# A change to a kernel

A Trainium2 kernel in Tile. Each change is traced through the code before it is run; then its result is given, and at the end why.

## The kernel

This version passes the check below. Parts that the changes do not touch are left out, as marked.

~~~python
import math
from contextlib import ExitStack
import concourse.bass as bass
import concourse.tile as tile
from concourse import mybir
from concourse._compat import with_exitstack
from concourse.masks import make_identity
F32 = mybir.dt.float32
BF16 = mybir.dt.bfloat16
I32 = mybir.dt.int32
AF = mybir.ActivationFunctionType
ALU = mybir.AluOpType
AX = mybir.AxisListType
PSUM = bass.MemoryType.PSUM
DRAM = bass.MemoryType.DRAM
P = 128
GN = 4
GE = 4
AHEAD = 3
TE = 18
UE = 9
EPS = 1e-5
SLOPE = 0.2
TOP_K = 2
CAPACITY_FACTOR = 1.25
@with_exitstack
def gnn_ffn_kernel(ctx: ExitStack, tc: tile.TileContext, x, src, dst, W, att_src, att_dst, bias,
                   g_gamma, g_beta, Wr, br, W1, b1, W2, b2, f_gamma, f_beta, out):
    nc = tc.nc
    N, D = x.shape
# ... lines 31 to 33 left out
    NX, _, F = W1.shape
    KD = D // P
    KF = F // P
    KH = HC // P
    C1 = C + 1
    MW = H * C1
    TW = MW + H
    NT = -(-N // P)
    NA = (NT + 1) * P
    groups = [list(range(t, min(t + GN, NT))) for t in range(0, NT, GN)]
    def rows(t):
        return min(P, N - t * P)
    ctx.enter_context(tc.manual_schedule())
    keep = ctx.enter_context(tc.tile_pool(name="keep", bufs=1))
    dram = ctx.enter_context(tc.tile_pool(name="dram", bufs=1, space=DRAM))
# ... lines 49 to 54 stand in the diff
        full = [t for t in ts if rows(t) == P]
        got = []
        if full:
            a = t2d[full[0] * P:(full[-1] + 1) * P, 0:w]
            got.append((P, 0, len(full), a.rearrange("(c p) d -> p c d", p=P)))
        if len(full) < len(ts):
            t = ts[-1]
            a = t2d[t * P:t * P + rows(t), 0:w]
            got.append((rows(t), len(full), len(ts), a.rearrange("(c p) d -> p c d", c=1)))
        return got
    def spans(ts):
        full = [t for t in ts if rows(t) == P]
        got = [(P, 0, len(full))] if full else []
        if len(full) < len(ts):
            got.append((rows(ts[-1]), len(full), len(ts)))
        return got
    def across(v, n):
        return bass.AP(tensor=v.tensor, offset=v.offset, ap=[[0, P], [1, n]])
    first = ExitStack()
    once = first.enter_context(tc.tile_pool(name="once", bufs=1))
    early = ExitStack()
    pa1 = early.enter_context(tc.tile_pool(name="pa1", bufs=1))
    W_sb = pa1.tile([P, KD, HC], F32, name="W_sb")
    nc.scalar.dma_start(W_sb, W.rearrange("(k p) f -> p k f", p=P))
    att_c = pa1.tile([P, 2, KH], F32, name="att_c")
    for s, att in enumerate((att_src, att_dst)):
        with nc.allow_non_contiguous_dma(reason="one value of each row"):
            nc.scalar.dma_start(att_c[:, s, :], bass.AP(tensor=att.tensor, offset=att.offset,
                                                        ap=[[1, P], [P, KH]]))
    def load_rows(pool, name, of, ts, bufs):
        got = pool.tile([P, GN, D], F32, name=name, bufs=bufs)
        for r, c0, c1, a in node_rows(of, ts, D):
            nc.sync.dma_start(got[:r, c0:c1, :], a)
        return got
    pa = early.enter_context(tc.tile_pool(name="pa", bufs=3))
    xg = {i: load_rows(pa, "xa", x, ts, 5) for i, ts in enumerate(groups[:4])}
# ... lines 91 to 94 left out
    FAR = 2 * N + 2 * P
    drow_i = pa1.tile([P, CE], I32, name="drow_i")
    nc.gpsimd.memset(drow_i, FAR)
    at = 0
# ... lines 99 to 109 left out
    with nc.allow_non_contiguous_dma(reason="one target of each row"):
        for col, at, row0, n in ((0, 0, 0, NC_), (1, CE - 1, 0, NC_ - 1), (1, E - 1, NC_ - 1, 1),
                                 (2, CE, 0, NC_ - 1), (3, CE - 1, 0, NC_ - 1)):
# ... lines 113 to 116 left out
    vec = {}
    for name, v in (("bias", bias), ("gg", g_gamma), ("gb", g_beta), ("fg", f_gamma), ("fb", f_beta)):
        vec[name] = keep.tile([P, D], F32, name=f"v_{name}")
        nc.sync.dma_start(vec[name], across(v, D))
    Wr_sb = keep.tile([P, KD, NX], F32, name="Wr_sb")
# ... lines 122 to 128 left out
    ident = keep.tile([P, P], F32, name="ident")
    make_identity(nc, ident)
# ... lines 131 to 146 left out
    w1s = keep.tile([P, TOP_K, KD, F], F32, name="w1s")
    w2s = keep.tile([P, TOP_K, KF, D], F32, name="w2s")
    b1c = keep.tile([P, KF, TOP_K], F32, name="b1c")
    b2c = keep.tile([P, KD, TOP_K], F32, name="b2c")
    chosen = keep.tile([1, TOP_K + 1, NX], F32, name="chosen")
    def moments(pool, mv, ts, get):
        bn = pool.tile([P, GN, 6], F32, name="bn")
        for j, t in enumerate(ts):
            r = rows(t)
            nc.vector.bn_stats(bn[:r, j, :], get(j, r))
            nc.vector.bn_aggr(mv[:r, j, :], bn[:r, j, :])
    def inverse_std(pool, rstd, mv, ts):
        std = pool.tile([P, GN], F32, name="std")
        for r, c0, c1 in spans(ts):
            nc.scalar.activation(std[:r, c0:c1], mv[:r, c0:c1, 1], AF.Sqrt, bias=eps[:r])
            nc.vector.reciprocal(rstd[:r, c0:c1], std[:r, c0:c1])
    def norm_stats(pool, mv, rstd, ts, get):
        moments(pool, mv, ts, get)
        inverse_std(pool, rstd, mv, ts)
# ... lines 166 to 170 left out
    nc.vector.tensor_scalar(prow, pcol, 1.0, None, op0=ALU.add)
    nc.gpsimd.tensor_copy(t3_all[:, :, 6 * H], prow.to_broadcast([P, NT]))
    psa = early.enter_context(tc.tile_pool(name="psa", bufs=2, space=PSUM))
# ... lines 174 to 179 left out
    for k in range(KH):
        pw = psa.tile([P, 2, D], F32, name="pT")
        for d in range(KD):
            nc.tensor.transpose(pw[:, 0, d * P:(d + 1) * P], W_sb[:, d, k * P:(k + 1) * P], ident)
        nc.vector.tensor_copy(WT[:, k, :], pw[:, 0, :])
    WE = pa1.tile([P, KD, HC + 2 * H], F32, name="WE")
    nc.vector.tensor_copy(WE[:, :, :HC], W_sb)
    for d in range(KD):
        pw = psa.tile([P, 2, D], F32, name="pT")
# ... lines 189 to 195 left out
    def row_stats(q):
        if q >= len(pairs):
            return
        g, ts = q // PG, groups[q // PG]
        if q % PG == 0:
            if g not in xg:
                xg[g] = load_rows(pa, "xa", x, ts, 5)
            stats[g] = (pa.tile([P, GN, 2], F32, name="mv"), pa.tile([P, GN], F32, name="rstd"),
                        pa.tile([P, GN, 6], F32, name="bn"))
        mv, rstd, bn = stats[g]
        for t in pairs[q]:
            r, j = rows(t), t % GN
            nc.vector.bn_stats(bn[:r, j, :], xg[g][:r, j, :])
            nc.vector.bn_aggr(mv[:r, j, :], bn[:r, j, :])
        if pairs[q][-1] == ts[-1]:
            inverse_std(pa, rstd, mv, ts)
    def normed(q):
# ... lines 213 to 215 left out
        mv, rstd, _ = stats[g]
        xns[q] = pa.tile([P, 2, D], F32, name="xn")
        for i, t in enumerate(pairs[q]):
            r, j = rows(t), t % GN
            nc.vector.tensor_scalar(xns[q][:r, i, :], xg[g][:r, j, :], mv[:r, j, 0:1],
                                    rstd[:r, j:j + 1], op0=ALU.subtract, op1=ALU.mult)
        if pairs[q][-1] == groups[g][-1]:
            del stats[g], xg[g]
            if g + 4 < len(groups):
                xg[g + 4] = load_rows(pa, "xa", x, groups[g + 4], 5)
    def transposed(q):
        if q >= len(pairs):
            return
        pT = psa.tile([P, 2, D], F32, name="pT")
        xn = xns.pop(q)
        for i, t in enumerate(pairs[q]):
            r = rows(t)
            for d in range(KD):
                nc.tensor.transpose(pT[:, i, d * P:d * P + r], xn[:r, i, d * P:(d + 1) * P],
                                    ident[:r, :r])
        xTs[q] = pa.tile([P, 2, KD, P], F32, name="xT")
        pv = pT.rearrange("p i (d q) -> p i d q", d=KD)
        for r, c0, c1 in spans(pairs[q]):
            nc.scalar.copy(xTs[q][:, c0:c1, :, :r], pv[:, c0:c1, :, :r])
    def products(q):
        g, ts = q // PG, groups[q // PG]
# ... lines 242 to 245 left out
        xT = xTs.pop(q)
        for i, t in enumerate(pairs[q]):
            r = rows(t)
            for d in range(KD):
                nc.tensor.matmul(ph[:r, i, :HC + 2 * H], xT[:, i, d, :r], WE[:, d, :],
                                 start=(d == 0), stop=(d == KD - 1))
        t0 = pairs[q][0]
        j0 = t0 % GN
        for r, c0, c1 in spans(pairs[q]):
# ... lines 255 to 258 left out
        if pairs[q][-1] == ts[-1]:
            for r, c0, c1 in spans(ts):
# ... lines 261 to 264 left out
            for r, c0, c1, a in node_rows(table, ts, TW):
                nc.sync.dma_start(a, tb[:r, c0:c1, :])
            del tbs[g]
    def target_values(t0, t1):
        n = t1 - t0
        tg = tg_all[:, t0:t1, :]
        z = pa.tile([P, n, H], F32, name="z", bufs=1)
        nc.vector.tensor_copy(tg[:, :, :H], ad_all[:, t0:t1, H:])
        nc.vector.tensor_add(z, ad_all[:, t0:t1, :H], ad_all[:, t0:t1, H:])
        nc.vector.scalar_tensor_tensor(tg[:, :, H:], z, SLOPE, z, op0=ALU.mult, op1=ALU.max)
        left = tg
        for i in range(3):
            part = t3_all[:, t0:t1, 2 * H * i:2 * H * (i + 1)]
            nc.vector.tensor_copy(part, left)
            if i < 2:
                rest = pa.tile([P, n, 2 * H], F32, name=f"rest{i}", bufs=1)
                nc.vector.tensor_sub(rest, left, part)
                left = rest
    def tables(others):
# ... lines 284 to 291 left out
        for q in range(steps):
# ... lines 293 to 296 left out
            next(others, None)
# ... lines 298 to 301 left out
        for _ in others:
            pass
        target_values(done, NT)
    stat = keep.tile([P, NT, 3], F32, name="stat")
    mean = keep.tile([1, D], F32, name="mean")
    sm0 = keep.tile([1, D + 1], F32, name="sm0")
    def node_tiles(pool, ts, *sources):
        a = [pool.tile([P, GN, MW], F32, name=f"a{i}") for i in range(len(sources))]
        for a_s, a_d in zip(a, sources):
            for r, c0, c1, a_r in node_rows(a_d, ts, MW):
                nc.sync.dma_start(a_s[:r, c0:c1, :], a_r)
        xc = pool.tile([P, GN, D + 1], F32, name="xc")
# ... lines 314 to 320 stand in the diff
            av = a0[:r, c0:c1, :].rearrange("p t (h c) -> p t h c", h=H)
            nc.vector.tensor_scalar(den[:r, c0:c1, :], av[:, :, :, C], 1e-16, None, op0=ALU.add)
            nc.vector.reciprocal(den[:r, c0:c1, :], den[:r, c0:c1, :])
        yield
        o = (pool1 or pool).tile([P, GN, D], F32, name="o")
        ob = (pool1 or pool).tile([P, GN, D], F32, name="ob")
        for r, c0, c1 in spans(ts):
            n = c1 - c0
            av = a0[:r, c0:c1, :].rearrange("p t (h c) -> p t h c", h=H)
            nc.vector.tensor_tensor(
                o[:r, c0:c1, :].rearrange("p t (h c) -> p t h c", h=H), av[:, :, :, :C],
                den[:r, c0:c1, :, None].to_broadcast([r, n, H, C]), ALU.mult)
            nc.vector.tensor_add(ob[:r, c0:c1, :], o[:r, c0:c1, :],
                                 vec["bias"][:r, None, :].to_broadcast([r, n, D]))
        yield
        mv = pool.tile([P, GN, 2], F32, name="mvc")
        moments(pool, mv, ts, lambda j, r: ob[:r, j, :])
# ... lines 338 to 340 left out
        inverse_std(pool, rstd, mv, ts)
        for r, c0, c1 in spans(ts):
            nc.vector.scalar_tensor_tensor(off[:r, c0:c1], mv[:r, c0:c1, 0], -1.0,
                                           rstd[:r, c0:c1], op0=ALU.mult, op1=ALU.mult)
        for j, t in enumerate(ts):
            r = rows(t)
            nc.scalar.activation(o[:r, j, :], ob[:r, j, :], AF.Identity, bias=off[:r, j:j + 1],
                                 scale=rstd[:r, j:j + 1])
        yield
        for r, c0, c1 in spans(ts):
            n = c1 - c0
            nc.vector.tensor_mul(ob[:r, c0:c1, :], o[:r, c0:c1, :],
                                 vec["gg"][:r, None, :].to_broadcast([r, n, D]))
            nc.vector.tensor_add(o[:r, c0:c1, :], ob[:r, c0:c1, :],
                                 vec["gb"][:r, None, :].to_broadcast([r, n, D]))
        yield
        mv2 = pool.tile([P, GN, 2], F32, name="mv2")
        for r, c0, c1 in spans(ts):
            nc.vector.scalar_tensor_tensor(
                xc[:r, c0:c1, :D], o[:r, c0:c1, :], 0.0, xc[:r, c0:c1, :D],
                op0=ALU.max, op1=ALU.add)
        moments(pool, mv2, ts, lambda j, r: xc[:r, j, :D])
        yield
        rstd2 = pool.tile([P, GN], F32, name="rstd2")
        inverse_std(pool, rstd2, mv2, ts)
        for r, c0, c1 in spans(ts):
            nc.vector.tensor_copy(stat[:r, t0 + c0:t0 + c1, 0], mv2[:r, c0:c1, 0])
            nc.vector.tensor_copy(stat[:r, t0 + c0:t0 + c1, 1], rstd2[:r, c0:c1])
            nc.vector.tensor_copy(xc[:r, c0:c1, D], mv2[:r, c0:c1, 0])
            nc.vector.scalar_tensor_tensor(stat[:r, t0 + c0:t0 + c1, 2], mv2[:r, c0:c1, 0], -1.0,
# ... lines 371 to 380 stand in the diff
        for d in range(KD):
            nc.tensor.matmul(p[:, d:d + 1], m[:, d * P:(d + 1) * P], ones_r[:, 0:1],
                             start=True, stop=True)
        yield
        mean_c = pool.tile([P, KD], F32, name=f"mean_c{name}")
        nc.vector.tensor_copy(mean_c, p[:, :KD])
        yield
        p_lg = p[:1, KD:KD + NX]
        for d in range(KD):
            nc.tensor.matmul(p_lg, mean_c[:, d:d + 1], Wr_sb[:, d, :],
                             start=(d == 0), stop=(d == KD - 1))
# ... lines 392 to 395 left out
    def best(pool, v, oh, name):
        vj = v[:, None, :].to_broadcast([1, NX, NX])
        ve = v[:, :, None].to_broadcast([1, NX, NX])
        gt, same, tied, ahead = (pool.tile([1, NX, NX], F32, name=f"{n}{name}")
                                 for n in ("gt", "same", "tied", "ahead"))
# ... lines 401 to 403 left out
        nc.vector.tensor_add(ahead, gt, tied)
        yield
        rank = pool.tile([1, NX], F32, name=f"rank{name}")
        nc.vector.tensor_reduce(rank, ahead, AX.X, ALU.add)
# ... lines 408 to 411 left out
    wrow_d = dram.tile([NT, CT], BF16, name="wrow_d")
    jrow = once.tile([P, P], F32, name="jrow")
    in_order = once.tile([1, 1], I32, name="in_order")
    pq = early.enter_context(tc.tile_pool(name="pq", bufs=1))
    psq = early.enter_context(tc.tile_pool(name="psq", bufs=1, space=PSUM))
    def stretches():
# ... lines 418 to 422 left out
        nc.vector.tensor_scalar(jrow, i_pj, prow, None, op0=ALU.add)
# ... lines 424 to 432 left out
        nc.vector.tensor_scalar(tcol, pcol, float(P), None, op0=ALU.mult)
# ... lines 434 to 443 left out
        nc.vector.tensor_reduce(bound, under, AX.X, ALU.add)
        nc.vector.tensor_scalar(bound, bound, float(P), None, op0=ALU.mult)
# ... lines 446 to 450 left out
        nc.vector.tensor_reduce(n_less, less, AX.X, ALU.add)
        yield
        here = pq.tile([P, NT], F32, name="here")
        nc.vector.tensor_scalar(here, first_f, bound, n_less, op0=ALU.is_equal, op1=ALU.mult)
# ... lines 455 to 457 left out
        nc.vector.scalar_tensor_tensor(here, past, float(CE), here, op0=ALU.mult, op1=ALU.max)
# ... lines 459 to 483 left out
        nc.vector.tensor_reduce(bad[:, 2:3], down[:, 1:], AX.X, ALU.add)
# ... lines 485 to 498 left out
        nc.vector.tensor_reduce(n_bad, many, AX.X, ALU.add)
# ... lines 500 to 508 left out
        for k0 in range(0, TE, 4):
            n = min(4, TE - k0)
            p_t = psq.tile([P, 4, P], F32, name="p_t")
            for k in range(n):
                nc.tensor.transpose(p_t[:, k, :NT], srow[:NT, (k0 + k) * P:(k0 + k + 1) * P],
                                    ident[:NT, :NT])
# ... lines 515 to 518 left out
    ewc = keep.tile([P, 3 * TOP_K], F32, name="ewc")
    hit = keep.tile([1, 1], I32, name="hit")
    def route(pool, p0):
        def row(name, *shape):
            return pool.tile([1, *shape], F32, name=f"r_{name}", bufs=1)
        lg = yield from logits(p0, pool, mean, "")
        def softmax(v, name):
            mx, sh, ex, sm, rc, res = (row(f"{name}{i}", n)
                                       for i, n in enumerate((1, NX, NX, 1, 1, NX)))
# ... lines 528 to 532 left out
            nc.vector.tensor_reduce(sm, ex, AX.X, ALU.add)
            nc.vector.reciprocal(rc, sm)
            nc.vector.tensor_scalar(res, ex, rc, None, op0=ALU.mult)
            return res
        rw = yield from softmax(lg, "sa")
        capacity = float(math.ceil(N * CAPACITY_FACTOR / NX))
        load = row("load", NX)
        nc.vector.tensor_scalar(load, rw, float(N), 1e-30, op0=ALU.mult, op1=ALU.max)
# ... lines 541 to 543 left out
        nc.vector.tensor_scalar(sc, il, capacity, 1.0, op0=ALU.mult, op1=ALU.min)
# ... lines 545 to 554 left out
        nc.vector.tensor_reduce(ew[:, :2 * TOP_K], prod, AX.X, ALU.add)
# ... lines 556 to 560 left out
        nc.vector.tensor_scalar(dn, ed, 1.0, None, op0=ALU.add)
# ... lines 562 to 564 left out
        nc.vector.tensor_scalar(wd, oh[:, 0, :], ew[:, 2:3], None, op0=ALU.mult)
        nc.vector.scalar_tensor_tensor(oh[:, 2, :], oh[:, 1, :], ew[:, 3:4], wd,
                                       op0=ALU.mult, op1=ALU.add)
# ... lines 568 to 575 left out
        nc.vector.tensor_reduce(right, lk, AX.X, ALU.add)
        nc.vector.tensor_copy(ew[:, 2 * TOP_K:], right[:, :TOP_K])
        nc.vector.tensor_scalar(hit, right[:, TOP_K:], float(TOP_K), None, op0=ALU.is_equal)
        yield
        p_ew = p0[:, 16:16 + 3 * TOP_K]
        nc.tensor.matmul(p_ew, ones_r, ew, start=True, stop=True)
        yield
        nc.vector.tensor_copy(ewc, p_ew)
    def by_tiles():
        AH = 2
        UW = UE * (6 * H + 1)
        units = [(t, k0) for t in range(NT) for k0 in range(0, TE, UE)]
# ... lines 588 to 600 stand in the diff
                got[u] = pwg.tile([P, UE, TW], F32, name="rows_w")
                for k in range(UE):
                    nc.gpsimd.indirect_dma_start(
                        out=got[u][:, k, :], out_offset=None, in_=table,
                        in_offset=bass.IndirectOffsetOnAxis(ap=src_c[:, k0 + k, t:t + 1], axis=0))
            def tile_rows(t):
                if t < NT:
                    wb[t] = pw.tile([P, CT], BF16, name="wb")
                    nc.sync.dma_start(wb[t], wrow_d[t:t + 1, :].to_broadcast([P, CT]))
            def across_rows(u):
                t, k0 = u
                ohT[u] = pw.tile([P, UE * P], BF16, name="ohT", bufs=3)
# ... lines 613 to 625 left out
            def weights(u):
                rs = got[u]
                av = ad[u][:, :UW].rearrange("p (k v) -> p k v", k=UE)
                adv = pw.tile([P, UE, 2 * H], F32, name="adv")
                nc.vector.tensor_reduce(
                    adv, av[:, :, :6 * H].rearrange("p k (s v) -> p k v s", s=3), AX.X, ALU.add)
# ... lines 632 to 634 left out
                nc.vector.scalar_tensor_tensor(z2, z, SLOPE, z, op0=ALU.mult, op1=ALU.max)
# ... lines 636 to 639 left out
            def edge_rows(u):
                av = ad[u][:, :UW].rearrange("p (k v) -> p k v", k=UE)
                oh[u] = pw.tile([P, UE, P], F32, name="oh")
                nc.vector.tensor_tensor(oh[u], jrow[:, None, :].to_broadcast([P, UE, P]),
                                        av[:, :, 6 * H:].to_broadcast([P, UE, P]), ALU.is_equal)
            def messages(u):
                ms[u] = pw.tile([P, UE, MW], F32, name="ms")
                w = ad.pop(u)[:, UW:].rearrange("p (k h) -> p k h", h=H)
                nc.vector.tensor_tensor(
                    ms[u].rearrange("p t (h c) -> p t h c", h=H),
                    got.pop(u)[:, :, :MW].rearrange("p t (h c) -> p t h c", h=H),
                    w[:, :, :, None].to_broadcast([P, UE, H, C1]), ALU.mult)
            def sums(u):
                t, k0 = u
                if k0 == 0:
                    po[t] = psw.tile([P, MW], F32, name="po_w")
                m, e = ms.pop(u), oh.pop(u)
                for k in range(UE):
                    nc.tensor.matmul(po[t], e[:, k, :], m[:, k, :], start=(k0 + k == 0),
                                     stop=(k0 + k == TE - 1))
            def node_sums(t):
                j, r = t % GN, rows(t)
# ... lines 662 to 668 stand in the diff
                lg = yield from logits(p, pe, mean0, "_l")
                yield
                yield from best(pe, lg, guess, "_l")
                yield
                prod = pe.tile([1, TOP_K, NX], F32, name="prod_l")
                for k in range(TOP_K):
                    nc.vector.tensor_mul(prod[:, k, :], guess[:, k, :], number)
                which = pe.tile([1, TOP_K], F32, name="which")
                nc.vector.tensor_reduce(which, prod, AX.X, ALU.add)
                which_i = pe.tile([1, TOP_K], I32, name="which_i")
# ... lines 679 to 681 left out
                for k in range(TOP_K):
# ... lines 683 to 686 left out
                    with nc.allow_non_contiguous_dma(reason="one row of biases"):
# ... lines 688 to 690 left out
            def experts(g):
                ts = groups[g]
                xe = load_rows(pe, "xe", x1, ts, 1)
                yield
                for j, t in enumerate(ts):
                    r = rows(t)
                    nc.scalar.activation(xe[:r, j, :], xe[:r, j, :], AF.Identity,
                                         bias=stat[:r, t, 2:3], scale=stat[:r, t, 1:2])
                yield
                n = sum(rows(t) for t in ts)
                pT = []
                for d in range(KD):
                    pT.append(psh.tile([P, GN * P], F32, name="ph_e"))
                    for j, t in enumerate(ts):
                        r = rows(t)
                        nc.tensor.transpose(pT[d][:, j * P:j * P + r],
                                            xe[:r, j, d * P:(d + 1) * P], ident[:r, :r])
                yield
                xT = pe.tile([P, KD, GN * P], F32, name="xT_e", bufs=2)
                for d in range(KD):
                    nc.scalar.copy(xT[:, d, :n], pT[d][:, :n])
                hT = pe.tile([P, TOP_K * KF, GN * P], F32, name="hT_e")
                ph = {}
                def hidden(m):
                    k, c = divmod(m, KF)
                    ph[m] = psh.tile([P, GN * P], F32, name="ph_e")
                    for d in range(KD):
                        nc.tensor.matmul(ph[m][:, :n], w1s[:, k, d, c * P:(c + 1) * P],
                                         xT[:, d, :n], start=(d == 0), stop=(d == KD - 1))
                def gelu(m):
                    k, c = divmod(m, KF)
                    nc.scalar.activation(hT[:, m, :n], ph.pop(m)[:, :n], AF.Gelu,
# ... lines 723 to 729 left out
                for k in range(TOP_K):
                    y = pe.tile([P, KD, GN * P], F32, name=f"y{k}_e")
                    for d in range(KD):
# ... lines 733 to 738 left out
                        nc.vector.scalar_tensor_tensor(y[:, d, :n], py[:, :n], b2c[:, d, k:k + 1],
                                                       xT[:, d, :n], op0=ALU.add, op1=ALU.add)
                    nc.sync.dma_start(both_rows(k, ts), y[:, :, :n])
            def further(chains):
                return [c for c in chains if next(c, chains) is None]
# ... lines 744 to 751 left out
            running, with_nodes, sought = [], {}, None
            EG = 7
            begun, free_at = 0, 0
            def forward(n):
                nonlocal running, sought, begun, free_at
                running = further(running)
                for g in [g for g, c in with_nodes.items() if c not in running]:
                    del with_nodes[g]
                    if g == 0:
                        sought = likely()
                        running.append(sought)
                if (sought is not None and sought not in running and free_at <= n <= U - 12
                        and begun < len(groups) and begun not in waiting
                        and begun not in with_nodes):
                    running.append(experts(begun))
                    begun, free_at = begun + 1, n + EG
            waiting = set(range(len(groups)))
            for n in range(U + 2):
                if n + AH < U:
                    gather(units[n + AH])
                if n < U:
                    t, k0 = units[n]
                    if k0 == 0 and t % GN == 0:
                        group[t // GN] = node_tiles(pcw, groups[t // GN], table)
# ... lines 776 to 779 left out
                    edge_rows(units[n])
                if n + 2 < U:
                    across_rows(units[n + 2])
                if n < U:
                    messages(units[n])
                if 1 <= n <= U:
                    sums(units[n - 1])
                if n > 1 and units[n - 2][1] + UE >= TE:
                    t = units[n - 2][0]
                    node_sums(t)
# ... lines 790 to 806 stand in the diff
                forward(n)
# ... lines 808 to 818 stand in the diff
                while chains or g < len(groups):
                    if g < len(groups) and n % EG == 0:
                        chains.append(experts(g))
                        g += 1
                    chains = further(chains)
                    n += 1
                    yield
            was_hit = nc.values_load(hit, min_val=0, max_val=1)
            with tc.If(was_hit != 0) as cmp:
                weighted_sums(pe, take, psm, ahead, others())
            with cmp.Else():
                general(pe, take, psh, psm)
    def by_scatter():
        with tc.tile_pool(name="pb1", bufs=1) as pb1, tc.tile_pool(name="pbg", bufs=AHEAD + 2) as pbg, \
                tc.tile_pool(name="pb", bufs=2) as pb, \
                tc.tile_pool(name="pss", bufs=2, space=PSUM) as pss, \
                tc.tile_pool(name="pso", bufs=4, space=PSUM) as pso:
            for ts in groups:
                for r, c0, c1, a in node_rows(target, ts, 2 * H):
# ... lines 838 to 845 left out
            nc.scalar.dma_start(acc[0][N:N + P, :], zero[:, :MW])
            for ts in groups:
                tc0 = pb.tile([P, GN, MW], F32, name="tc0")
                for (r, c0, c1, a), (_, _, _, a_o) in zip(node_rows(table, ts, MW),
                                                          node_rows(acc[0], ts, MW)):
                    nc.scalar.dma_start(tc0[:r, c0:c1, :], a)
                    nc.scalar.dma_start(a_o, tc0[:r, c0:c1, :])
            before = pb1.tile([P, P], F32, name="before")
            nc.vector.tensor_scalar(before, i_pj, 0.0, None, op0=ALU.is_lt)
            spare = pb1.tile([P, 1], F32, name="spare")
            nc.vector.tensor_scalar(spare, pcol, float(N), None, op0=ALU.add)
# ... lines 857 to 868 left out
            for r, c0, c1 in ((P, 0, TM), (ET, TM, TA)):
                if r and c1 > c0:
                    nc.vector.tensor_copy(dst_f[:r, c0:c1], dst_i[:r, c0:c1])
                    nc.vector.tensor_scalar(to_spare[:r, c0:c1], dst_f[:r, c0:c1], -1.0, spare[:r],
                                            op0=ALU.mult, op1=ALU.add)
            egroups = [(P, list(range(t, min(t + GE, TM)))) for t in range(0, TM, GE)]
            if ET:
                egroups.append((ET, [TM]))
            got = {}
            def gather(g, k):
# ... lines 879 to 881 left out
                if k == 0:
                    got[g] = (pbg.tile([P, GE, TW], F32, name="rows_s"),
                              pbg.tile([P, GE, 2 * H], F32, name="rows_t"))
                for to, table_, idx in ((got[g][0], table, src_i), (got[g][1], target, dst_i)):
                    nc.gpsimd.indirect_dma_start(
                        out=to[:r, k, :], out_offset=None, in_=table_,
                        in_offset=bass.IndirectOffsetOnAxis(ap=idx[:r, ts[k]:ts[k] + 1], axis=0))
            eq, where = {}, {}
            def equal_targets(g):
                r, ts = egroups[g]
                n, t0 = len(ts), ts[0]
                ps = pss.tile([P, GE, P], F32, name="ps")
                for k, t in enumerate(ts):
                    nc.tensor.transpose(ps[:, k, :r], dst_f[:r, t:t + 1].to_broadcast([r, P]),
                                        ident[:r, :r])
                eq[g] = pb.tile([P, GE, P], F32, name="eq", bufs=3)
                nc.vector.tensor_tensor(eq[g][:r, :n, :r], ps[:r, :n, :r],
                                        dst_f[:r, t0:t0 + n, None].to_broadcast([r, n, r]),
                                        ALU.is_equal)
                eb = pb.tile([P, GE, P], F32, name="eb")
                nc.vector.tensor_tensor(eb[:r, :n, :r], eq[g][:r, :n, :r],
                                        before[:r, None, :r].to_broadcast([r, n, r]), ALU.mult)
                cnt = pb.tile([P, GE], F32, name="cnt")
                nc.vector.tensor_reduce(cnt[:r, :n], eb[:r, :n, :r], AX.X, ALU.add)
                off = pb.tile([P, GE], F32, name="off")
                nc.vector.scalar_tensor_tensor(off[:r, :n], cnt[:r, :n], 0.0,
                                               to_spare[:r, t0:t0 + n], op0=ALU.is_gt, op1=ALU.mult)
                where[g] = pb.tile([P, GE], I32, name="where", bufs=3)
                nc.vector.tensor_tensor(where[g][:r, :n], off[:r, :n], dst_f[:r, t0:t0 + n], ALU.add)
            sums = {}
            def messages(g):
                r, ts = egroups[g]
                n = len(ts)
                rs, rt = got.pop(g)
# ... lines 916 to 918 left out
                nc.vector.scalar_tensor_tensor(z2[:r, :n], z[:r, :n], SLOPE, z[:r, :n],
                                               op0=ALU.mult, op1=ALU.max)
# ... lines 921 to 925 left out
                nc.vector.tensor_tensor(
                    ms[:r, :n].rearrange("p t (h c) -> p t h c", h=H),
                    rs[:r, :n, :MW].rearrange("p t (h c) -> p t h c", h=H),
                    pe[:r, :n, :, None].to_broadcast([r, n, H, C1]), ALU.mult)
                sums[g] = pb.tile([P, GE, MW], F32, name="sums", bufs=3)
                e = eq.pop(g)
# ... lines 932 to 935 left out
            def scatter(g, k):
# ... lines 937 to 939 left out
                nc.gpsimd.indirect_dma_start(
                    out=acc[ts[k] % 2],
                    out_offset=bass.IndirectOffsetOnAxis(ap=where[g][:r, k:k + 1], axis=0),
                    in_=sums[g][:r, k, :], in_offset=None, compute_op=ALU.add)
# ... lines 944 to 950 left out
                    equal_targets(g + 1)
                for k in range(GE):
                    if g + AHEAD < len(egroups):
                        gather(g + AHEAD, k)
                    scatter(g, k)
                del sums[g], where[g]
        with tc.tile_pool(name="pgc", bufs=2) as pgc, \
                tc.tile_pool(name="psg", bufs=1, space=PSUM) as psc:
            pm = psc.tile([1, D + 1], F32, name="pm")
            for ts in groups:
# ... lines 961 to 967 stand in the diff
            row_mean(mean, sm, N)
            for _ in route(pgc, psc.tile([P, D], F32, name="p_r")):
# ... lines 970 to 979 stand in the diff
        def take(kind):
            taken[kind] += 1
            return whole[:, kind, taken[kind] % SLOTS]
        return take
    def fill(to, of, ts):
        for r, c0, c1, a in node_rows(of, ts, D):
            nc.sync.dma_start(to[:r, c0:c1, :], a)
        return to
    def both_rows(k, ts):
# ... lines 989 to 995 stand in the diff
        ohc = pr.tile([NX, TOP_K + 1], F32, name="ohc")
        nc.vector.tensor_copy(ohc, p_oh[:NX, 0, :TOP_K + 1])
        wdc = pr.tile([NX, P], F32, name="wdc")
        nc.vector.tensor_copy(wdc, ohc[:, TOP_K:].to_broadcast([NX, P]))
        nc.tensor.matmul(p_oh[:, 1, :D], wdc, b2_sb, start=True, stop=True)
        b2w = pr.tile([P, D], F32, name="b2w")
        nc.vector.tensor_copy(b2w, p_oh[:, 1, :D])
        for w_s, w_d, kn in ((w1s, W1, KD), (w2s, W2, KF)):
            flat = w_d.rearrange("e r c -> (e r) c")
            for k in range(TOP_K):
                at = pr.tile([P, 1], F32, name="at")
                nc.vector.scalar_tensor_tensor(at, ewc[:, k:k + 1], float(kn * P), pcol,
                                               op0=ALU.mult, op1=ALU.add)
                for c in range(kn):
                    ix = pr.tile([P, 1], I32, name="ix")
                    nc.vector.tensor_scalar(ix, at, float(c * P), None, op0=ALU.add)
                    nc.gpsimd.indirect_dma_start(
                        out=w_s[:, k, c, :], out_offset=None, in_=flat,
                        in_offset=bass.IndirectOffsetOnAxis(ap=ix, axis=0))
# ... lines 1015 to 1021 stand in the diff
        nc.vector.tensor_copy(b1c, p_b1[:, 0, :KF * TOP_K].rearrange("p (c k) -> p c k", k=TOP_K))
        ready = {}
        def tokens(i):
            ts = groups[i]
            xd = fill(take(2), x1, ts)
            xf = take(0)
            for j, t in enumerate(ts):
                r = rows(t)
# ... lines 1030 to 1043 stand in the diff
                                     b2w[:r, None, :].to_broadcast([r, c1 - c0, D]))
            ready[i] = (xd, xT, xb, n)
        tokens(0)
        for i, ts in enumerate(groups):
            xd, xT, xb, n = ready.pop(i)
            hT = [take(1).rearrange("p (m a) c -> p m (a c)", m=2)
                  for _ in range(TOP_K * KF // 2)]
            for k in range(TOP_K):
                for c in range(KF):
                    m = k * KF + c
                    ph = psh.tile([P, GN * P], F32, name="ph_e")
                    for d in range(KD):
                        nc.tensor.matmul(ph[:, :n], w1s[:, k, d, c * P:(c + 1) * P], xT[:, d, :n],
                                         start=(d == 0), stop=(d == KD - 1))
                    nc.scalar.activation(hT[m // 2][:, m % 2, :n], ph[:, :n], AF.Gelu,
                                         bias=b1c[:, c, k:k + 1])
            if i + 1 < len(groups):
                tokens(i + 1)
            y = take(0)
            for j, t in enumerate(ts):
                r = rows(t)
# ... lines 1065 to 1069 left out
                nc.vector.tensor_add(y[:r, j, :], py[:r, :D], xb[:r, j, :])
            mv = pr.tile([P, GN, 2], F32, name="mvg")
            rstd = pr.tile([P, GN], F32, name="rstdg")
            norm_stats(pr, mv, rstd, ts, lambda j, r: y[:r, j, :])
            yn = take(0)
            for j, t in enumerate(ts):
                r = rows(t)
                nc.vector.tensor_scalar(yn[:r, j, :], y[:r, j, :], mv[:r, j, 0:1],
                                        rstd[:r, j:j + 1], op0=ALU.subtract, op1=ALU.mult)
            for r, c0, c1 in spans(ts):
                m = c1 - c0
                nc.gpsimd.tensor_mul(y[:r, c0:c1, :], yn[:r, c0:c1, :],
                                     vec["fg"][:r, None, :].to_broadcast([r, m, D]))
                nc.vector.tensor_add(yn[:r, c0:c1, :], y[:r, c0:c1, :],
                                     vec["fb"][:r, None, :].to_broadcast([r, m, D]))
                nc.vector.tensor_add(yn[:r, c0:c1, :], yn[:r, c0:c1, :], xd[:r, c0:c1, :])
            for r, c0, c1, a in node_rows(out, ts, D):
                nc.sync.dma_start(a, yn[:r, c0:c1, :])
    def final_loads(take, i):
        if i >= len(groups):
            return None
        ts = groups[i]
        n = sum(rows(t) for t in ts)
# ... lines 1093 to 1135 stand in the diff
                nc.vector.scalar_tensor_tensor(off[:r, c0:c1], mv[:r, c0:c1, 0], -1.0,
# ... lines 1137 to 1152 stand in the diff
        weighed(0)
        transposed(0)
        weighed(1)
        statistics(0)
        transposed(1)
        for i in range(NG):
            normed(i)
            weighed(i + 2)
# ... lines 1161 to 1172 stand in the diff
    with cmp.Else():
        by_scatter()
    first.close()
_INS = ['x', 'src', 'dst', 'L0_gnn_W', 'L0_gnn_att_src', 'L0_gnn_att_dst', 'L0_gnn_bias',
        'L0_gnn_ln_gamma', 'L0_gnn_ln_beta', 'L0_ffn_Wr', 'L0_ffn_br', 'L0_ffn_W1', 'L0_ffn_b1',
        'L0_ffn_W2', 'L0_ffn_b2', 'L0_ffn_gamma', 'L0_ffn_beta']
def kernel(**inputs):
    import numpy as _np
    import concourse.bacc as _bacc
    import concourse.tile as _tile
    from concourse import mybir as _mybir
# ... lines 1184 to 1186 left out
    for name in _INS:
        a = _np.ascontiguousarray(inputs[name])
        arrays[f"in_{name}_dram"] = a
        args.append(nc.dram_tensor(f"in_{name}_dram", a.shape, _mybir.dt.from_np(a.dtype), kind="ExternalInput").ap())
    shape = arrays["in_x_dram"].shape
    args.append(nc.dram_tensor("out_0_dram", shape, _mybir.dt.float32, kind="ExternalOutput").ap())
# ... lines 1193 to 1196 left out
~~~

## The check

Each version is built for the chip and then run in the instruction-level simulator with its race detector on. The run must end, and the outputs must be finite and agree with the reference within bounds. A version can fail by a data race, a semaphore race, a deadlock, NaN or inf, wrong values, a read of memory that it has not written, or a refusal by the build. The simulator fills memory that was never written with NaN and refuses most reads of bytes that still belong to an earlier tile. Tile gives a tile its slot at its first write; tiles of one tag take their slots in the order in which the code first writes them, while other ready work may be reordered; a deadlock over slots is found when the kernel is built. The race detector takes semaphore waits and drains, with what follows from them, as order. Queue order serves between TensorE's matmuls and transposes, except in the row-tile case below; on another engine it does not order a compute instruction's write after an earlier compute instruction's read, whatever the distance. It also counts as data races, when nothing orders them, two engines on one PSUM bank and 32-partition quadrant, reads included; two matmuls from different row tiles of one tiling mode into one bank and quadrant; and two Pool instructions in which different Q7 cores both read or both write the same 16 partitions, the cores being counted from each operand's start partition. A wait on an engine's compute instruction covers its earlier compute instructions. Most reads of SBUF or PSUM bytes last written under another tensor's name are refused, padding included.

## Change 1, to the kernel above

~~~diff
--- before.py
+++ after.py
@@ -49,6 +49,7 @@
     table = dram.tile([N, TW], F32, name="table")
     target = dram.tile([N, 2 * H], F32, name="target")
     x1 = dram.tile([N, D], F32, name="x1")
+    x1b = dram.tile([N, D], F32, name="x1b")
     acc = [dram.tile([NA, MW], F32, name=f"acc{i}") for i in range(2)]
     both = [dram.tile([D, N], F32, name=f"both{i}") for i in range(2)]
     def node_rows(t2d, ts, w):
@@ -314,7 +315,7 @@
         for r, c0, c1, a_r in node_rows(x, ts, D):
             nc.sync.dma_start(xc[:r, c0:c1, :D], a_r)
         return *a, xc
-    def nodes(pool, pm, a0, xc, ts, apart=0, pool1=None):
+    def nodes(pool, pm, a0, xc, ts, parts=((0, NT),), pool1=None):
         t0 = ts[0]
         den = pool.tile([P, GN, H], F32, name="den")
         for r, c0, c1 in spans(ts):
@@ -371,10 +372,17 @@
                                            rstd2[:r, c0:c1], op0=ALU.mult, op1=ALU.mult)
         for j, t in enumerate(ts):
             r = rows(t)
-            nc.tensor.matmul(pm, stat[:r, t, 1:2], xc[:r, j, :], start=(t in (0, apart)),
-                             stop=(t in (apart - 1, NT - 1)))
+            nc.tensor.matmul(pm[-1], stat[:r, t, 1:2], xc[:r, j, :],
+                             start=any(t == a for a, _ in parts),
+                             stop=any(t == b - 1 for _, b in parts))
         for r, c0, c1, a in node_rows(x1, ts, D):
             nc.sync.dma_start(a, xc[:r, c0:c1, :D])
+        yield
+        for r, c0, c1 in spans(ts):
+            nc.vector.tensor_add(ob[:r, c0:c1, :], xc[:r, c0:c1, :D],
+                                 vec["fb"][:r, None, :].to_broadcast([r, c1 - c0, D]))
+        for r, c0, c1, a in node_rows(x1b, ts, D):
+            nc.sync.dma_start(a, ob[:r, c0:c1, :])
     def row_mean(to, sm, n):
         nc.vector.tensor_scalar(to, sm[:, :D], sm[:, D:], 1.0 / n, op0=ALU.subtract, op1=ALU.mult)
     def logits(p, pool, m, name):
@@ -588,13 +596,16 @@
         with tc.tile_pool(name="pe", bufs=1) as pe, \
                 tc.tile_pool(name="pcw", bufs=2) as pcw, tc.tile_pool(name="pco", bufs=1) as pco, \
                 tc.tile_pool(name="psh", bufs=3, space=PSUM) as psh, \
-                tc.tile_pool(name="psc", bufs=1, space=PSUM) as psc, ExitStack() as st:
+                ExitStack() as st:
             of_edges = ExitStack()
+            psc = of_edges.enter_context(tc.tile_pool(name="psc", bufs=1, space=PSUM))
             pw = of_edges.enter_context(tc.tile_pool(name="pw", bufs=2))
             pwg = of_edges.enter_context(tc.tile_pool(name="pwg", bufs=AH + 2))
             psa2 = of_edges.enter_context(tc.tile_pool(name="psa2", bufs=2, space=PSUM))
             psw = of_edges.enter_context(tc.tile_pool(name="psw", bufs=2, space=PSUM))
-            pm = psc.tile([1, D + 1], F32, name="pm")
+            pm = [psc.tile([1, D + 1], F32, name="pm")]
+            LATE = groups[-2][0]
+            parts = ((0, GN), (GN, LATE), (LATE, NT))
             got, wb, ohT, oh, ad, ms, po, group = {}, {}, {}, {}, {}, {}, {}, {}
             def gather(u):
                 t, k0 = u
@@ -662,7 +673,7 @@
                 a0 = group[t // GN][0]
                 nc.vector.tensor_add(a0[:r, j, :], po.pop(t)[:r], a0[:r, j, :])
             def likely():
-                nc.vector.tensor_copy(sm0, pm)
+                nc.vector.tensor_copy(sm0, pm[-1])
                 mean0 = pe.tile([1, D], F32, name="mean0")
                 row_mean(mean0, sm0, GN * P)
                 p = psh.tile([P, GN * P], F32, name="ph_e")
@@ -790,17 +801,19 @@
                     g = t // GN
                     if t == groups[g][-1]:
                         a0, xc = group.pop(g)
-                        with_nodes[g] = nodes(pcw, pm, a0, xc, groups[g], GN, pco)
+                        with_nodes[g] = nodes(pcw, pm, a0, xc, groups[g], parts, pco)
                         running.append(with_nodes[g])
                         waiting.discard(g)
                 forward(n)
+            assert all(groups[g][0] >= LATE for g in with_nodes)
+            sm = pe.tile([1, D + 1], F32, name="sm")
+            nc.vector.tensor_add(sm, sm0, pm[-1])
             of_edges.close()
             pf = st.enter_context(tc.tile_pool(name="pf", bufs=1))
             take = slots(pf)
-            psm = st.enter_context(tc.tile_pool(name="psm", bufs=2, space=PSUM))
-            ahead = [final_loads(take, i) for i in range(SLOTS - 1)]
-            for i in range(BETA):
-                with_beta(ahead[i], groups[i])
+            psm = st.enter_context(tc.tile_pool(name="psm", bufs=5, space=PSUM))
+            ahead = [final_loads(take, i) for i in range(SLOTS)]
+            pm.append(psm.tile([P, 2, D], F32, name="mix").rearrange("p a c -> p (a c)")[:1, :D + 1])
             n = U + 2
             while running:
                 running.sort(key=lambda c: c not in with_nodes.values())
@@ -808,11 +821,10 @@
                 n += 1
             warm = pe.tile([P, 1], F32, name="warm")
             nc.scalar.activation(warm, ones_c, AF.Exp)
-            sm = pe.tile([1, D + 1], F32, name="sm")
-            nc.vector.tensor_add(sm, sm0, pm)
+            nc.vector.tensor_add(sm, sm, pm[-1])
             row_mean(mean, sm, N)
-            p_r = psm.tile([P, 2, 512], F32, name="mix")
-            for _ in route(pe, p_r[:, 0, :]):
+            p_r = psm.tile([P, 2, D], F32, name="mix")
+            for _ in route(pe, p_r.rearrange("p a c -> p (a c)")):
                 pass
             def others():
                 chains, g, n = [], begun, 0
@@ -961,7 +973,7 @@
                 a0, a1, xc = node_tiles(pgc, ts, *acc)
                 for r, c0, c1 in spans(ts):
                     nc.vector.tensor_add(a0[:r, c0:c1, :], a0[:r, c0:c1, :], a1[:r, c0:c1, :])
-                for _ in nodes(pgc, pm, a0, xc, ts):
+                for _ in nodes(pgc, [pm], a0, xc, ts):
                     pass
             sm = pgc.tile([1, D + 1], F32, name="sm")
             nc.vector.tensor_copy(sm, pm)
@@ -970,10 +982,10 @@
                 pass
         with tc.tile_pool(name="pg1", bufs=1) as pg1, tc.tile_pool(name="pgf", bufs=1) as pgf, \
                 tc.tile_pool(name="psgh", bufs=3, space=PSUM) as psgh, \
-                tc.tile_pool(name="psgm", bufs=2, space=PSUM) as psgm:
+                tc.tile_pool(name="psgm", bufs=5, space=PSUM) as psgm:
             general(pg1, slots(pgf), psgh, psgm)
     SLOTS = 7
-    BETA = 4
+    MIXED = 16
     def slots(pool):
         whole = pool.tile([P, 3, SLOTS, GN, D], F32, name="whole")
         taken = [0, 0, 0]
@@ -989,7 +1001,7 @@
         c0 = ts[0] * P
         return both[k].rearrange("(d p) n -> p d n", p=P)[:, :, c0:c0 + sum(rows(t) for t in ts)]
     def general(pr, take, psh, psm):
-        p_oh = psm.tile([P, 2, 512], F32, name="mix")
+        p_oh = psm.tile([P, 2, D], F32, name="mix")
         for k in range(TOP_K + 1):
             nc.tensor.matmul(p_oh[:NX, 0, k:k + 1], chosen[:, k, :], ones_r[:, 0:1],
                              start=True, stop=True)
@@ -1015,7 +1027,7 @@
         for k in range(TOP_K):
             nc.vector.tensor_scalar(w2s[:, k], w2s[:, k], ewc[:, TOP_K + k:TOP_K + k + 1],
                                     None, op0=ALU.mult)
-        p_b1 = psm.tile([P, 2, 512], F32, name="mix")
+        p_b1 = psm.tile([P, 2, D], F32, name="mix")
         for c in range(KF):
             nc.tensor.matmul(p_b1[:, 0, c * TOP_K:(c + 1) * TOP_K], b1_sb[:, c * P:(c + 1) * P],
                              ohc[:, :TOP_K], start=True, stop=True)
@@ -1030,14 +1042,14 @@
                 nc.vector.tensor_scalar(xf[:r, j, :], xd[:r, j, :], stat[:r, t, 0:1],
                                         stat[:r, t, 1:2], op0=ALU.subtract, op1=ALU.mult)
             xT = take(0).rearrange("p (d a) c -> p d (a c)", d=KD)
-            pT = psm.tile([P, KD, GN * P], F32, name="mix")
             n = sum(rows(t) for t in ts)
             for d in range(KD):
+                pT = psm.tile([P, 2, D], F32, name="mix").rearrange("p a c -> p (a c)")
                 for j, t in enumerate(ts):
                     r = rows(t)
-                    nc.tensor.transpose(pT[:, d, j * P:j * P + r], xf[:r, j, d * P:(d + 1) * P],
+                    nc.tensor.transpose(pT[:, j * P:j * P + r], xf[:r, j, d * P:(d + 1) * P],
                                         ident[:r, :r])
-                nc.vector.tensor_copy(xT[:, d, :n], pT[:, d, :n])
+                nc.vector.tensor_copy(xT[:, d, :n], pT[:, :n])
             xb = take(1)
             for r, c0, c1 in spans(ts):
                 nc.gpsimd.tensor_add(xb[:r, c0:c1, :], xf[:r, c0:c1, :],
@@ -1093,43 +1105,47 @@
         got = [take(k) for k in range(TOP_K)]
         for k in range(TOP_K):
             nc.sync.dma_start(wide(got[k])[:, :, :n], both_rows(k, ts))
-        return *got, fill(take(TOP_K), x1, ts)
+        return *got, fill(take(TOP_K), x1b, ts)
     def wide(piece):
         return piece.rearrange("p (d a) c -> p d (a c)", d=KD)
-    def with_beta(got, ts):
-        for r, c0, c1 in spans(ts):
-            nc.gpsimd.tensor_add(got[2][:r, c0:c1, :], got[2][:r, c0:c1, :],
-                                 vec["fb"][:r, None, :].to_broadcast([r, c1 - c0, D]))
     def weighted_sums(pe, take, psm, ahead, others):
         NG = len(groups)
         held = dict(enumerate(ahead))
         ps, mvs = {}, {}
+        by = pe.tile([P, TOP_K, P], F32, name="by")
+        for k in range(TOP_K):
+            nc.vector.tensor_scalar(by[:, k, :], ident, ewc[:, 2 * TOP_K + k:2 * TOP_K + k + 1],
+                                    None, op0=ALU.mult)
         def weighed(i):
-            if i >= NG:
-                return
-            n = sum(rows(t) for t in groups[i])
-            u, v = (wide(piece)[:, :, :n] for piece in held[i][:2])
-            w0 = ewc[:, 2 * TOP_K:2 * TOP_K + 1]
-            nc.scalar.mul(u, u, w0)
-            nc.vector.scalar_tensor_tensor(v, v, ewc[:, 2 * TOP_K + 1:], u,
-                                           op0=ALU.mult, op1=ALU.add)
+            if i < MIXED:
+                n = sum(rows(t) for t in groups[i])
+                u, v = (wide(piece)[:, :, :n] for piece in held[i][:2])
+                nc.scalar.mul(u, u, ewc[:, 2 * TOP_K:2 * TOP_K + 1])
+                nc.vector.scalar_tensor_tensor(v, v, ewc[:, 2 * TOP_K + 1:], u,
+                                               op0=ALU.mult, op1=ALU.add)
         def transposed(i):
             if i >= NG:
                 return
-            v = wide(held[i][1])
-            ps[i] = psm.tile([P, GN, D], F32, name="mix")
+            u, v = (wide(piece) for piece in held[i][:2])
+            ps[i] = [psm.tile([P, 2, D], F32, name="mix") for _ in range(0, len(groups[i]), 2)]
             for j, t in enumerate(groups[i]):
                 r = rows(t)
                 for d in range(KD):
-                    nc.tensor.transpose(ps[i][:r, j, d * P:(d + 1) * P], v[:, d, j * P:j * P + r],
-                                        ident)
+                    to = ps[i][j // 2][:r, j % 2, d * P:(d + 1) * P]
+                    c = slice(j * P, j * P + r)
+                    if i < MIXED:
+                        nc.tensor.transpose(to, v[:, d, c], ident)
+                    else:
+                        for k, of in enumerate((u, v)):
+                            nc.tensor.matmul(to, of[:, d, c], by[:, k, :], start=(k == 0),
+                                             stop=(k == TOP_K - 1))
         def statistics(i):
             if i >= NG:
                 return
             mvs[i] = pe.tile([P, GN, 2], F32, name="mvf", bufs=3)
-            moments(pe, mvs[i], groups[i], lambda j, r: ps[i][:r, j, :])
+            moments(pe, mvs[i], groups[i], lambda j, r: ps[i][j // 2][:r, j % 2, :])
         def normed(i):
-            s, p, mv = held[i][0], ps.pop(i), mvs.pop(i)
+            p, mv = ps[i], mvs.pop(i)
             rstd, off = (pe.tile([P, GN], F32, name=name, bufs=3) for name in ("rstdf", "offf"))
             inverse_std(pe, rstd, mv, groups[i])
             for r, c0, c1 in spans(groups[i]):
@@ -1137,16 +1153,16 @@
                                                rstd[:r, c0:c1], op0=ALU.mult, op1=ALU.mult)
             for j, t in enumerate(groups[i]):
                 r = rows(t)
-                nc.scalar.activation(s[:r, j, :], p[:r, j, :], AF.Identity,
+                nc.scalar.activation(p[j // 2][:r, j % 2, :], p[j // 2][:r, j % 2, :], AF.Identity,
                                      bias=off[:r, j:j + 1], scale=rstd[:r, j:j + 1])
+        def stored(i):
+            s, _, xb = held.pop(i)
+            p = ps.pop(i)
             for r, c0, c1 in spans(groups[i]):
-                nc.gpsimd.tensor_mul(s[:r, c0:c1, :], s[:r, c0:c1, :],
-                                     vec["fg"][:r, None, :].to_broadcast([r, c1 - c0, D]))
-        def stored(i):
-            if i < 0:
-                return
-            s, _, xb = held.pop(i)
-            for r, c0, c1 in spans(groups[i]):
+                for c in range(c0, c1, 2):
+                    e = min(c + 2, c1)
+                    nc.vector.tensor_mul(s[:r, c:e, :], p[c // 2][:r, c % 2:c % 2 + e - c, :],
+                                         vec["fg"][:r, None, :].to_broadcast([r, e - c, D]))
                 nc.vector.tensor_add(s[:r, c0:c1, :], s[:r, c0:c1, :], xb[:r, c0:c1, :])
             for r, c0, c1, a in node_rows(out, groups[i], D):
                 nc.sync.dma_start(a, s[:r, c0:c1, :])
@@ -1161,12 +1177,10 @@
             next(others, None)
             statistics(i + 1)
             transposed(i + 2)
-            next(others, None)
-            stored(i - 1)
-            if i + BETA < NG:
-                with_beta(held[i + BETA], groups[i + BETA])
-            held[i + SLOTS - 1] = final_loads(take, i + SLOTS - 1)
-        stored(NG - 1)
+            if i % 2:
+                next(others, None)
+            stored(i)
+            held[i + SLOTS] = final_loads(take, i + SLOTS)
     ordered = nc.values_load(in_order, min_val=0, max_val=1)
     with tc.If(ordered != 0) as cmp:
         by_tiles()
~~~

### Trace

1. Hunks in order.
 - New DRAM tensor `x1b` [N, D].
 - `nodes` takes `parts` and a list `pm`; the start and stop flags change; a new step adds `fb` into `ob` and stores it to `x1b`.
 - `psc` moves into `of_edges`; `LATE` and `parts` appear.
 - `likely` reads `pm[-1]`.
 - After the loop: an assert, `sm = sm0 + pm[-1]`, `psm` with 5 buffers, 7 loads ahead, and a second `pm` from tag `mix`.
 - Second add into `sm`; `p_r` is flattened.
 - The scatter path passes `[pm]`; `psgm` has 5 buffers; `MIXED = 16`.
 - `general`: one-bank `mix` tiles and a `pT` per d.
 - Final path: `final_loads` reads `x1b`; `with_beta` goes; `by` is added; `weighed`, `transposed`, `statistics`, `normed` and `stored` change; the second `next(others)` runs only on odd i; loads run at i + 7.

2. PSUM space. `wide` regroups GN*D into KD pieces of GN*P, with KD = D/P; here D = 256 and KD = 2. `[P, 2, D]` F32 is 2048 bytes, one bank. During the edge loop: psh 3, psc 1, psa2 2, psw 2, total 8. Afterwards: psh 3 and psm 5, total 8. The scatter tail: psgh 3 and psgm 5, with psg closed earlier by its `with`, though the line that closes the early pools is not printed. The sum fits.

3. Shapes. `pm` from `mix` is `[:1, :257]` of 512 columns. `route` uses columns up to `16 + 3*TOP_K` = 22 and logits uses KD + NX; both fit 512. `p_oh[:, 1, :D]` starts at column 256, inside the bank, and `p_oh[:NX, 0, k]` fits. `p_b1[:, 0, ...]` holds KF*TOP_K columns, below 256. The [P, 512] `pT` in `general` is copied after each d, and the next d takes another slot.

4. Who writes `x1b` before `final_loads` reads it? The last step of every `nodes` chain writes it by `node_rows(x1b, ts, D)`. `while running:` drains them all before `route`, but `ahead` is issued before that drain. It loads groups 0 to 6, whose chains ended long before; `both` for groups 0 to 6 comes from experts begun every 7 units, also early. `ob` is last read by the `gb` add before the new write, so reuse inside a chain is dependency-tracked. It closes.

5. The partial means. `likely` reads group 0's total, then group 1 starts at t = GN. Can group 1's start come before that read? Group 0's last tile is summed at n = 2*3+3 = 9. Group 1's chain begins at n = 17 and reaches its matmul several calls later, while `likely` is appended when chain 0 ends and copies `sm0` at its first call. With the added yield chain 0 ends near n = 16, so the copy comes at about 17, before group 1's matmul at about 23.

6. The late split. Group -2 ends at n0 = 2*LATE+9 and the last n is 2*LATE+9+2s, where s is the number of tiles in the last group. Its matmul comes after five printed yields and any in lines 338 to 340. With one there, the matmul is the seventh call, at n0+6. It lies after the loop when 2s < 6, so for s of 1 or 2. For s of 3 or 4 it would overwrite the middle sum in psc. N is not printed, so s is unknown. The assert checks only that earlier groups are done. This stays open, resting on an unprinted size.

7. For s of 1 or 2: t = LATE starts in the new bank, and the last group's tiles follow without start in the same bank. The Trainium skill's PSUM page says start clears the bits over the bank and quadrant, so this accumulates properly. `sm` then takes all three parts: sm0, the middle and the late one. No other tile shares the bank.

8. Slots of `mix`. ps[0] and ps[1] take 4; `transposed(2)` needs 2 more with 5 buffers, and ps[0] is last read in `stored(0)`, issued afterwards. Is that a cycle? `stored(0)` reads ps[0], `vec["fg"]` and xb, none of which depends on `transposed(2)`. On even i the Vector work ahead of it is `statistics(i+1)` on a finished tile. On odd i a step of `others` lies between. Ready work may be reordered, so `stored` can go ahead.

9. `others` pace. Group NG-1 is loaded at i = NG-8, after NG-7 + floor((NG-7)/2) calls. For NG = 20 that is 19 calls. A second leftover chain starts at call 8 and has 12 of its steps by then; a third would start at call 15 and have 5. How many groups are left over, and how long a chain is, stand in lines left out. For a larger NG the margin grows.

10. Operands. `activation` reads and writes PSUM in F32, legal for ScalarE. `tensor_mul` has one PSUM input and one SBUF input. The GpSimd multiply that would have touched PSUM is now on Vector. The `by` matmul: lhsT is `of[:, d, c]` [P, r], rhs a scaled diagonal, giving v.T times the weight, summed over k, start at k = 0. Groups open one after another in a bank, each finished before the next start, so cleared bits cost nothing. `weighed` past NG is guarded by MIXED as long as NG is at least 16.

11. Bank conflicts: ScalarE in `normed(i)` and Vector `statistics(i+1)` work on different tiles and banks; `stored(i)` follows `normed(i)` through the tile's dependency.

12. Weighing. Nothing printed fails on every schedule. The riskiest are the split at LATE (step 6), the six tiles in five slots (step 8) and the slower `others` (step 9). The slot question closes through ready `stored` work. The others hang on unprinted sizes. The forecast is a pass with low confidence; wrong sums or an unwritten read of `both` would be the next guesses.

Verdict before the run: it passes the check (chance of passing: 57 in 100).

### Result

The version deadlocked.

~~~text
DeadlockException: Deadlock detected!
Tile ob_17516 (needed by I-17518, InstTensorTensor from kernel.py::334) is waiting for a slot of tag 'ob' (without tag= or offset=, a tile's tag is its name) of pool 'pco' (bufs=1); all of that tag's slots are held by ob_17396.
If the tiles on a line above must be live at the same time, raise bufs= for their tag or give some of them another tag.
  line 1207, in kernel: with _tile.TileContext(nc) as tc:
~~~

## Trying a fix

`ob_17516`, whose first write is `I-17518`, waits for the single `ob` slot of `pco`; `ob_17396` holds it. That fits the last two `nodes` chains, a last group of s tiles starting 2s units after its predecessor. `ob` is first written on call 2. The added final step uses it one call after the matmul, behind the next chain's first write when s is 2 (likely, given one yield in lines 338 to 340). `o` shares pool and first call, and its last use, in the `mv2` step, fitted before. A repair must end `ob` there too: `xc[:, :, :D]` is already final, so no buffer is needed. As a precaution for `mix`, `stored(i)` moves too: on odd i `next(others)` can put Vector work in the code after `transposed(i + 2)` and ahead of the freeing `stored(i)`.

~~~diff
--- before.py
+++ after.py
@@ -362,4 +362,9 @@
                 op0=ALU.max, op1=ALU.add)
         moments(pool, mv2, ts, lambda j, r: xc[:r, j, :D])
+        for r, c0, c1 in spans(ts):
+            nc.vector.tensor_add(ob[:r, c0:c1, :], xc[:r, c0:c1, :D],
+                                 vec["fb"][:r, None, :].to_broadcast([r, c1 - c0, D]))
+        for r, c0, c1, a in node_rows(x1b, ts, D):
+            nc.sync.dma_start(a, ob[:r, c0:c1, :])
         yield
         rstd2 = pool.tile([P, GN], F32, name="rstd2")
@@ -378,10 +383,4 @@
         for r, c0, c1, a in node_rows(x1, ts, D):
             nc.sync.dma_start(a, xc[:r, c0:c1, :D])
-        yield
-        for r, c0, c1 in spans(ts):
-            nc.vector.tensor_add(ob[:r, c0:c1, :], xc[:r, c0:c1, :D],
-                                 vec["fb"][:r, None, :].to_broadcast([r, c1 - c0, D]))
-        for r, c0, c1, a in node_rows(x1b, ts, D):
-            nc.sync.dma_start(a, ob[:r, c0:c1, :])
     def row_mean(to, sm, n):
         nc.vector.tensor_scalar(to, sm[:, :D], sm[:, D:], 1.0 / n, op0=ALU.subtract, op1=ALU.mult)
@@ -1178,7 +1177,7 @@
             statistics(i + 1)
             transposed(i + 2)
+            stored(i)
             if i % 2:
                 next(others, None)
-            stored(i)
             held[i + SLOTS] = final_loads(take, i + SLOTS)
     ordered = nc.values_load(in_order, min_val=0, max_val=1)
~~~

`ob` now ends in the same call as `o`, and the older chain runs first in `further`, so its last use precedes the next first write. The chain regains its former call count, and the late matmul keeps its place after the loop. `stored(i)` frees its `mix` slots before further `others` work, still ahead of the next load. No space is added. Left open are the pace of `others`, the SBUF total and the hidden `mix` or `ph_e` users. Chance of passing: 77 in 100.

The patched version passed the check.

The run confirms that ending `ob` in the `mv2` step clears the deadlock; the patched version was not run on a chip. It cures the fault for the check, giving up only the separate last step for the `fb` add. The words "A repair must end `ob` there too" were too strong: a second `ob` slot would be another repair, if space allows. The move of `stored(i)` was not tested alone, and whether the former order was a danger rests partly on left-out lines 733 to 738. Lines 338 to 340 were guessed at, and neither N nor the groups of the two `ob` tiles are printed, so that they belong to the last two chains is inferred.

## Why change 1 failed

Two rules decide: by the check's text, Tile gives a slot at a tile's first write, and tiles of one tag are first written in code order; and under `tc.manual_schedule()` each engine issues its instructions in the order written. With `bufs=1`, the next first write waits for the old tile's last use, so that use must not in turn have to wait for this write. The added `fb` add stood behind it in the code, on the same engine, and the build did not pull it forward. Before the change, the `gb` add, a call before the last read of `o`, was the last use of `ob` and protected these lines.

On a chip. The build stops while the instructions are being ordered, so no program exists and nothing reaches a chip.

The trace in hindsight. Step 4 went wrong. It said "`ob` is last read by the `gb` add before the new write, so reuse inside a chain is dependency-tracked. It closes." That checks data order inside one chain. It never asked how long the slot is now held, nor whether another chain asks for it meanwhile.

The code had `pco` with `bufs=1`, passed as `pool1`, and `assert all(groups[g][0] >= LATE for g in with_nodes)`, which allows the last two groups' chains to be live together. Step 6 had even placed the late matmul and kept s of 1 or 2 in play. By the printed yields, the new `ob` comes at n0+2s+1, so at n0+3 or n0+5, both before the added use at n0+6. The last read of `o`, at call 5 (n0+4), rules out s = 1 for a version that passes, since the new `o` would come at n0+3.

Steps 6 and 9 left doubts about the split and the pace of `others`. The patched version keeps both and passed the check. Step 8's ground was unsafe: it let `stored` go ahead because ready work may be reordered, yet here a Vector add issued behind a Vector write that waited for a slot was not pulled forward. The patched version moves `stored(i)` ahead of the odd step of `others`, so its pass does not show whether the former order of the `mix` slots closes. Step 12 repeated that ground in "The slot question closes through ready `stored` work", and its list of risks left out `ob`.

To carry over. When a change uses a tile again later in a generator whose instances interleave, compare the new last use with the next instance's first write of that tag against `bufs`, above all at a short last group. Dependency tracking inside one instance does not answer this.
